# A change to a kernel

A Trainium2 kernel in raw Bass. Each change is traced through the code before it is run; then its result is given, and at the end why.

## The inputs

The reference program's inputs, by name, type and shape:

~~~text
L0_attn_resid_pre: float32 [2, 1024, 256]
L0_attn_W_Q: float32 [16, 256, 128]
L0_attn_W_K: float32 [16, 256, 128]
L0_attn_W_V: float32 [16, 256, 128]
L0_attn_W_O: float32 [16, 128, 256]
L0_attn_b_Q: float32 [16, 128]
L0_attn_b_K: float32 [16, 128]
L0_attn_b_V: float32 [16, 128]
L0_attn_b_O: float32 [256]
L0_ffn_lut: float32 [16]
L0_ffn_gate_idx: int32 [688, 256]
L0_ffn_up_idx: int32 [688, 256]
L0_ffn_down_idx: int32 [256, 688]
L1_attn_W_in: float32 [256, 768]
L1_attn_b_in: float32 [768]
L1_attn_W_out: float32 [256, 256]
L1_attn_b_out: float32 [256]
L1_attn_gamma: float32 [256]
L1_attn_beta: float32 [256]
L1_ffn_w_fc: float32 [640, 256]
L1_ffn_w_proj: float32 [256, 640]
~~~

## The kernel

This version passes the check below. Parts that the changes do not touch are left out, as marked.

~~~python
from contextlib import ExitStack
import concourse.bass as bass
from concourse import mybir
F32 = mybir.dt.float32
F32R = mybir.dt.float32r
I32 = mybir.dt.int32
ALU = mybir.AluOpType
ACT = mybir.ActivationFunctionType
AX = mybir.AxisListType
P = 128
B, S, D = 2, 1024, 256
T = B * S // P
KT = D // P
H, DH = 16, 128
CH = 512
EPS = 1e-5
SCALE = float(DH) ** -0.5
INTER = 688
IT = 6
# ... lines 20 to 24 left out
class Unit:
    def __init__(self, h, o):
        self.h, self.o = h, o
        self.batch = o % 2
    def __add__(self, d):
        return Unit(self.h, self.o + d)
    def exists(self):
        return not isinstance(self.h, int) or 0 <= 2 * self.h + self.o < 2 * H
    def count(self, n, k):
        return self.h * (2 * n) + (n * self.o + k)
    def head(self, d=0):
        return self.h + (self.o // 2 + d)
    def has_head(self, d=0):
        return not isinstance(self.h, int) or 0 <= self.head(d) < H
def wait(eng, sem, value):
    if not isinstance(value, int) or value > 0:
        eng.wait_ge(sem, value)
def split_products(pe, out, parts, **flags):
    n = len(parts)
    for i, (whi, wlo, xhi, xlo) in enumerate(parts):
        pe.matmul(out, whi, xhi, start=(i == 0), stop=False, **flags)
        pe.matmul(out, whi, xlo, start=False, stop=False, **flags)
        last = pe.matmul(out, wlo, xhi, start=False, stop=(i == n - 1), **flags)
    return last
def front_block(nc, x, idx, lut, b_o, ident_d, acc, xt_hi, xt_lo, ident, load_first_head):
# ... lines 50 to 52 left out
    WCOLS = 2 * WG + IT * D
    with ExitStack() as ctx:
        def sb(name, shape, dt=F32):
            return ctx.enter_context(nc.sbuf_tensor(name, shape, dt))
        def pb(name, shape):
            return ctx.enter_context(nc.psum_tensor(name, shape, F32))
        def sem(name):
            return ctx.enter_context(nc.semaphore(name))
# ... lines 61 to 73 left out
        w_hi = sb("f_w_hi", [P, WCOLS], F32R)
        w_lo = sb("f_w_lo", [P, WCOLS], F32R)
# ... lines 76 to 80 left out
        up = [pb(f"f_up{i}", [P, CH]) for i in range(2)]
# ... lines 82 to 102 left out
        whi_done = sem("f_whi_done")
        wlo_done = sem("f_wlo_done")
# ... lines 105 to 214 left out
        def _(dve):
# ... lines 216 to 227 left out
            dve.tensor_tensor(dlut[:, :], lut_sb[:, :].rearrange("p (j two) -> p j two", two=2)[:, :, 1],
                              lut_sb[:, :].rearrange("p (j two) -> p j two", two=2)[:, :, 0],
                              ALU.subtract).then_inc(dlut_done, 1)
            for g in range(G):
# ... lines 232 to 235 left out
                last.then_inc(stats_done, 1)
                dve.wait_ge(stats_done, 2 * g + 1)
                for t in ts:
                    last = dve.bn_aggr(mv[:, t, :], stats[:, t, :])
                last.then_inc(stats_done, 1)
                dve.wait_ge(stats_done, 2 * g + 2)
                dve.tensor_scalar(veps[:, g * TG:(g + 1) * TG], mv[:, g * TG:(g + 1) * TG, 1], EPS, None,
                                  ALU.add).then_inc(var_done, 1)
            for g in range(G):
# ... lines 245 to 248 left out
                for t in range(g * TG, (g + 1) * TG):
                    last = dve.tensor_scalar(xn[:, t, :], acc[:, t, :], mv[:, t, 0:1], rstd[:, t:t + 1],
                                             ALU.subtract, ALU.mult)
                last.then_inc(xn_done, 1)
            def hidden(c, i):
# ... lines 254 to 258 left out
                dve.tensor_tensor(h32[0:m, i % 2, :], up[i % 2][0:m, :], sg[0:m, i % 2, :],
                                  ALU.mult).then_inc(h_done, 1)
            def add_down(c):
# ... lines 262 to 265 left out
                dve.tensor_tensor(t, t, down[:, :, 0:D], ALU.add).then_inc(acc_done, 1)
            bits(0)
            for m, (off, cols) in enumerate(PIECES):
                if m + 1 < len(PIECES):
                    bits(m + 1)
                for n in range(KT * m, KT * (m + 1) if m < G else 0):
                    g, kt = n // KT, n % KT
                    dve.wait_ge(xt_hi_done, n + 1)
                    dve.tensor_tensor(xt_lo[:, kt, g * CH:(g + 1) * CH], xtb[n % 4][:, :],
                                      xt_hi[:, kt, g * CH:(g + 1) * CH].bitcast(F32),
                                      ALU.subtract).then_inc(xt_lo_done, 1)
# ... lines 277 to 296 left out
        def _(pe):
            pe.wait_ge(ident_in, 16)
            for n in range(G * KT):
# ... lines 300 to 303 left out
                for t in range(TG):
                    last = pe.transpose(xtb[n % 4][:, t * P:(t + 1) * P],
                                        xn[:, g * TG + t, kt * P:(kt + 1) * P], ident[:, :])
                last.then_inc(xt_tr, 1)
# ... lines 308 to 312 left out
            def down_products(c, i):
                m = ISIZE[i]
                pe.wait_ge(wlo_done, 8 + -(-(i + 1) * 4 // IT))
                pe.wait_ge(hlo_done, c * IT + i + 1)
                for t in range(TG):
# ... lines 318 to 321 left out
                    last = pe.matmul(o, lo, wd_hi[0:m, i, :], start=False, stop=(i == IT - 1))
                last.then_inc(down_step, 1)
            for c in range(0, G):
                xs = [(xt_hi[:, kt, bass.ds(c * CH, CH)], xt_lo[:, kt, bass.ds(c * CH, CH)])
                      for kt in range(KT)]
                for i in range(IT):
                    cols = slice(IOFF[i], IOFF[i] + ISIZE[i])
                    if i % (IT // 2) == 0:
                        pe.wait_ge(wlo_done, 4 if i == 0 else 8)
# ... lines 331 to 335 left out
                    split_products(pe, up[i % 2][0:ISIZE[i], :],
                                   [(wu_hi[:, kt, cols], wu_lo[:, kt, cols], *xs[kt]) for kt in range(KT)]
                                   ).then_inc(up_done, 1)
                pe.wait_ge(acc_done, c)
# ... lines 340 to 365 stand in the diff
        rot_a = sb("a_rot_a", [P, 2, CH])
# ... lines 367 to 376 stand in the diff
        den_eps = sb("a_den_eps", [P, 2, QT])
        rec = sb("a_rec", [P, 2, QT])
        wt = [sb("a_wt0", [P, QT // 2, CH]), sb("a_wt1", [P, QT, CH])]
        z_hi = sb("a_z_hi", [P, S], F32R)
        z_lo = sb("a_z_lo", [P, S], F32R)
        scores = [ctx.enter_context(nc.psum_tensor(f"a_scores{i}", [P, S], F32)) for i in range(2)]
        banks = [ctx.enter_context(nc.psum_tensor(f"a_bank{i}", [P, CH], F32)) for i in range(4)]
        whi_done = sem("a_whi_done")
        wlo_done = sem("a_wlo_done")
        wohi_done = sem("a_wohi_done")
        wolo_done = sem("a_wolo_done")
        proj_done = sem("a_proj_done")
        rot_done = sem("a_rot_done")
# ... lines 390 to 397 stand in the diff
        mask_done = sem("a_mask_done")
        max_done = sem("a_max_done")
        nmax_done = sem("a_nmax_done")
        exp_done = sem("a_exp_done")
        mult_done = sem("a_mult_done")
        sum_done = sem("a_sum_done")
        tr_done = sem("a_tr_done")
        wt_done = sem("a_wt_done")
        dene_done = sem("a_dene_done")
        rec_done = sem("a_rec_done")
        pv_done = sem("a_pv_done")
        zhi_done = sem("a_zhi_done")
# ... lines 410 to 415 stand in the diff
            x, d = next((x, d) for x, (kind0, d, k0) in enumerate(JOBS) if (kind0, k0) == (kind, k))
            return w + -d, x
        def place(w, kind, k):
            slot, x = turn(w, kind, k)
            return banks[(slot.o % 2 * len(JOBS) + x) % 4]
        def take_bank(pe, w, kind, k):
            slot, x = turn(w, kind, k)
            y = x - 4
# ... lines 424 to 442 stand in the diff
                        pe.wait_ge(acc_done, b.count(4, k0 + 1))
                    break
                y -= 4
            return place(w, kind, k)
        block = ctx.enter_context(nc.Block())
# ... lines 448 to 456 stand in the diff
                             ).then_inc(raw_o_in, 16)
            def slot(u):
                if u.o % 2 == 0 and u.exists() and not (isinstance(u.h, int) and u.head() == 0):
# ... lines 460 to 465 stand in the diff
            for h in range(1, H - 1):
                slot(Unit(h, 0))
                slot(Unit(h, 1))
            slot(Unit(H - 1, 0))
            slot(Unit(H - 1, 1))
            slot(Unit(H, 0))
        @block.scalar
        def _(act):
            def qk_hi_of(n):
                act.wait_ge(raw_in, n * 16 + 16)
# ... lines 476 to 484 stand in the diff
            def slot(u):
# ... lines 486 to 499 stand in the diff
                    if w.batch and w.exists() and w.has_head(1):
                        act.wait_ge(out_done, w.count(4, 4))
                        o_hi_of(w.head(1))
                def sign(d, j):
                    w = u + d
                    if not w.exists():
                        return
                    act.wait_ge(scores_done, w.count(8, j + 1))
                    before = w if j >= 4 else w + -1
# ... lines 509 to 522 stand in the diff
                    w = u + d
# ... lines 524 to 530 stand in the diff
                    if not w.exists():
                        return
                    mat, c = (KMAT, QMAT)[m % 2], m // 2
                    act.wait_ge(rotsum_done, w.count(4, m + 1))
                    if (w + -2).exists():
# ... lines 536 to 561 stand in the diff
                        return
                    act.wait_ge(pv_done, w.count(2, c + 1))
                    if (w + -1).exists():
                        act.wait_ge(out_done, (w + -1).count(4, 2 * c + 2))
# ... lines 566 to 576 stand in the diff
            slot(Unit(0, -1))
            slot(Unit(0, 0))
            slot(Unit(0, 1))
            for h in range(1, H - 1):
# ... lines 581 to 583 left out
            slot(Unit(H - 1, 1))
            slot(Unit(H, 0))
        @block.gpsimd
        def _(pool):
            def qkv_lo_of(a, b, done):
                pool.wait_ge(whi_done, done)
# ... lines 590 to 595 stand in the diff
                                   ALU.subtract).then_inc(wolo_done, 1)
            def slot(u):
                def weights_qk_lo(d):
# ... lines 599 to 608 stand in the diff
                        o_lo_of(w.head(1))
                def mask(d, j):
                    w = u + d
# ... lines 612 to 626 stand in the diff
                        return
                    pool.wait_ge(rot_done, w.count(4, m + 1))
                    pool.tensor_tensor(rot_a[:, m % 2, :], rot_a[:, m % 2, :], rot_b[:, m % 2, :],
                                       ALU.add).then_inc(rotsum_done, 1)
                def qk_lower(d, m):
# ... lines 632 to 634 left out
                    mat, c = (KMAT, QMAT)[m % 2], m // 2
                    pool.wait_ge(qkhi_done, w.count(4, m + 1))
                    r = slice(c * CH, (c + 1) * CH)
# ... lines 638 to 650 stand in the diff
            slot(Unit(0, 0))
            slot(Unit(0, 1))
            for h in range(1, H - 1):
                slot(Unit(h, 0))
                slot(Unit(h, 1))
            slot(Unit(H - 1, 0))
# ... lines 657 to 659 left out
        def _(dve):
            def slot(u):
                def magnitudes(d, j):
                    w = u + d
                    if not w.exists():
                        return
# ... lines 666 to 673 stand in the diff
                    w = u + d
                    if not w.exists():
                        return
                    dve.wait_ge(max_done, w.count(8, j + 1))
                    dve.tensor_scalar(nmax[:, w.batch, j:j + 1], top[:, w.batch, j:j + 1], -1.0, None,
                                      ALU.mult).then_inc(nmax_done, 1)
                def rotate(d, m):
                    w = u + d
# ... lines 682 to 688 stand in the diff
                    ps = place(w, "proj", m)
                    r = slice(c * CH, (c + 1) * CH)
                    dve.scalar_tensor_tensor(out=rot_a[:, m % 2, :], in0=ps[:, :], scalar=bias[:, mat:mat + 1],
                                             in1=cos[:, r], op0=ALU.add, op1=ALU.mult)
                    for a, b in ((0, 64), (64, 0)):
                        last = dve.scalar_tensor_tensor(
# ... lines 695 to 697 left out
                    last.then_inc(rot_done, 1)
                def weights_t(d, job):
                    w = u + d
                    if not w.exists():
                        return
                    t = tile_of(job)
                    half, col = t // 4, t % 4 * P
                    a = 4 * (job - TJ[t])
                    b = min(a + 4, t + 1)
                    dve.wait_ge(tr_done, w.count(12, job + 1))
                    if (w + -1).exists():
# ... lines 709 to 714 stand in the diff
                        return
                    dve.wait_ge(sum_done, w.count(8, 4 * c + 4))
                    t = slice(4 * c, 4 * c + 4)
                    dve.tensor_scalar(den_eps[:, w.batch, t], den[:, w.batch, t], 1e-6, None,
                                      ALU.add).then_inc(dene_done, 1)
                    dve.wait_ge(dene_done, w.count(2, c + 1))
                    dve.reciprocal(rec[:, w.batch, t], den_eps[:, w.batch, t]).then_inc(rec_done, 1)
                def z_lower(d, c):
# ... lines 723 to 727 left out
                    dve.tensor_tensor(z_lo[:, r], place(w, "pv", c)[:, :], z_hi[:, r].bitcast(F32),
                                      ALU.subtract).then_inc(zlo_done, 1)
                def add_out(d, q):
                    w = u + d
                    if not w.exists():
                        return
                    dve.wait_ge(out_done, w.count(4, q + 1))
                    if (w + -1).exists():
                        dve.wait_ge(acc_done, (w + -1).count(4, q + 1))
                    dve.wait_ge(rec_done, w.count(2, q // 2 + 1))
                    for i in range(2):
                        t = 2 * q + i
                        rows = acc[:, w.batch * QT + t, :]
                        last = dve.scalar_tensor_tensor(
                            out=rows, in0=place(w, "out", q)[:, i * D:(i + 1) * D],
                            scalar=rec[:, w.batch, t:t + 1], in1=rows, op0=ALU.mult, op1=ALU.add)
# ... lines 744 to 757 stand in the diff
            for h in range(1, H - 1):
                slot(Unit(h, 0))
                slot(Unit(h, 1))
            slot(Unit(H - 1, 0))
            slot(Unit(H - 1, 1))
            slot(Unit(H, 0))
        @block.tensor
        def _(pe):
            def slot(u):
                def score(d, j):
                    w = u + d
                    if not w.exists():
                        return
                    pe.wait_ge(qklo_done, w.count(4, 2 if j < 4 else 4))
                    if j >= 2 or (w + -1).exists():
                        pe.wait_ge(max_done, w.count(8, j - 1))
                    q = slice(j * P, (j + 1) * P)
                    q_hi, q_lo = qk_hi[:, w.batch, QMAT, q], qk_lo[:, w.batch, QMAT, q]
                    for a in range(0, (j + 1) * P, CH):
                        r = slice(a, min(a + CH, (j + 1) * P))
                        last = split_products(pe, scores[j % 2][:, r],
                                              [(q_hi, q_lo, qk_hi[:, w.batch, KMAT, r],
                                                qk_lo[:, w.batch, KMAT, r])])
                    last.then_inc(scores_done, 1)
                def project(d, m):
# ... lines 783 to 791 stand in the diff
                                   [(w_hi[:, mat, kt, :], w_lo[:, mat, kt, :], xt_hi[:, kt, r], xt_lo[:, kt, r])
                                    for kt in range(KT)]).then_inc(proj_done, 1)
                def transposes(d, job):
                    w = u + d
                    if not w.exists():
                        return
                    t = tile_of(job)
                    pe.wait_ge(mult_done, w.count(8, t + 1))
                    a = 4 * (job - TJ[t])
# ... lines 801 to 833 stand in the diff
                        return
                    pe.wait_ge(zlo_done, w.count(2, q // 2 + 1))
                    pe.wait_ge(wolo_done, w.head() + 1)
                    bank = take_bank(pe, w, "out", q)
                    for i in range(2):
                        r = slice((2 * q + i) * P, (2 * q + i + 1) * P)
                        o = bank[:, i * D:(i + 1) * D]
                        pe.matmul(o, z_hi[:, r], wo_hi[:, :], start=True, stop=False)
                        pe.matmul(o, z_hi[:, r], wo_lo[:, :], start=False, stop=False)
                        last = pe.matmul(o, z_lo[:, r], wo_hi[:, :], start=False, stop=True)
                    last.then_inc(out_done, 1)
                project(1, K0); transposes(-1, 8); value_product(-1, 0, 0); transposes(-1, 9)
# ... lines 846 to 855 stand in the diff
            for h in range(1, H - 1):
                slot(Unit(h, 0))
                slot(Unit(h, 1))
            slot(Unit(H - 1, 0))
            slot(Unit(H - 1, 1))
            slot(Unit(H, 0))
def back_block(nc, w_in_d, b_q_d, b_kv_d, w_out_d, b_out_d, gb_d, w_fc_d, w_proj_d, cos_d, sin_d, out,
# ... lines 863 to 865 left out
    TB = S // P
    R = D // 4
    NW = HID * D
    with ExitStack() as ctx:
        def sb(name, shape, dt=F32):
            return ctx.enter_context(nc.sbuf_tensor(name, shape, dt))
        def pb(name, shape):
            return ctx.enter_context(nc.psum_tensor(name, shape, F32))
        def sem(name):
            return ctx.enter_context(nc.semaphore(name))
# ... lines 876 to 891 left out
        cos = sb("b_cos", [P, TB, R])
        sin = sb("b_sin", [P, TB, R])
# ... lines 894 to 934 left out
        tr_done = sem("b_tr_done")
# ... lines 936 to 1117 left out
        def _(dve):
# ... lines 1119 to 1241 left out
            def add_output(n):
# ... lines 1243 to 1245 left out
                dve.tensor_tensor(t, t, kvb[n % 2][:, :].rearrange("p (t n) -> p t n", t=2),
                                  ALU.add).then_inc(out_done, 1)
# ... lines 1248 to 1262 left out
        def _(pe):
            for which, done in ((0, norm1), (1, norm2)):
                for g in range(G):
                    pe.wait_ge(done, g + 1)
                    for kt in range(KT):
# ... lines 1268 to 1270 left out
                        for t in range(TG):
                            last = pe.transpose(fcb[n % 4][:, t * P:(t + 1) * P],
                                                xn[:, g * TG + t, kt * P:(kt + 1) * P], ident[:, :])
                        last.then_inc(tr_done, 1)
            def column_gate(b):
# ... lines 1276 to 1279 left out
                for half in range(KT):
                    for t in range(TB):
                        last = pe.matmul(small[:, 4 + KT * b + half:5 + KT * b + half],
                                         kvs[b][:, t, half * P:(half + 1) * P], inv[:, t:t + 1],
                                         start=(t == 0), stop=(t == TB - 1))
                last.then_inc(a_done, 1)
# ... lines 1286 to 1312 left out
            def hidden(n):
# ... lines 1314 to 1317 left out
                for kt in range(KT):
                    w = w_fc[:, kt, i * P:(i + 1) * P]
                    pe.matmul(fcb[n % 4][:, :], w, xt_hi[:, kt, r], start=(kt == 0), stop=False)
                    last = pe.matmul(fcb[n % 4][:, :], w, xt_lo[:, kt, r], start=False,
                                     stop=(kt == KT - 1))
                last.then_inc(fc_done, 1)
            def outputs(g):
                pe.wait_ge(wal_done, g // 2 + 1)
                pe.wait_ge(ql_done, KT * (g + 1))
                for k in range(2):
                    if g:
                        pe.wait_ge(out_done, 2 * g + k - 1)
                    for i in range(2):
# ... lines 1331 to 1339 left out
                        for j in range(HT):
                            s = slice(t * P, (t + 1) * P)
                            pe.matmul(o, hts_hi[g % 2][:, j, s], w_proj[:, j, :], start=False, stop=False)
                            last = pe.matmul(o, hts_lo[g % 2][:, j, s], w_proj[:, j, :], start=False,
                                             stop=(j == HT - 1))
                    last.then_inc(y_done, 1)
# ... lines 1346 to 1359 left out
def build(nc, x, w_qkv, w_o, b_o, lut, idx, w_in, b_q, b_kv, w_out, b_out, gb, w_fc, w_proj,
          ident_d, tri_d, cos_t, sin_t, cos_r, sin_r, out):
    with ExitStack() as ctx:
        def sb(name, shape, dt=F32):
            return ctx.enter_context(nc.sbuf_tensor(name, shape, dt))
# ... lines 1365 to 1370 stand in the diff
                return ahead.enter_context(nc.sbuf_tensor(name, shape, F32))
            raw = ahead_sb("a_raw", [P, RAW])
            raw_o = ahead_sb("a_raw_o", [P, D])
            tri = ahead_sb("a_tri", [P, P])
            cos = ahead_sb("a_cos", [P, S])
            sin = ahead_sb("a_sin", [P, S])
# ... lines 1377 to 1380 left out
            def load_first_head(sp):
                sp.dma_start(raw[:, :], w_qkv[0]).then_inc(raw_in, 16)
                sp.dma_start(raw_o[:, :], w_o[0]).then_inc(raw_o_in, 16)
                sp.dma_start(tri[:, :], tri_d).then_inc(tri_in, 16)
# ... lines 1385 to 1391 stand in the diff
def kernel(**inputs):
# ... lines 1393 to 1408 left out
    w_qkv = _np.pad(_np.concatenate([w3, b3], -1), ((0, 1), (0, 0), (0, 0)))
# ... lines 1410 to 1420 left out
    cos, sin = _np.cos(angle).astype(f32), _np.sin(angle).astype(f32)
# ... lines 1422 to 1447 left out
        args.append(nc.dram_tensor(name, v.shape, _mybir.dt.from_np(v.dtype), kind="ExternalInput").ap())
# ... lines 1449 to 1452 left out
~~~

## The check

Each version is built for the chip and then run in the instruction-level simulator with its race detector on. The run must end, and the outputs must be finite and agree with the reference within bounds. A version can fail by a data race, a semaphore race, a deadlock, NaN or inf, wrong values, a read of memory that it has not written, or a refusal by the build. The simulator fills memory that was never written with NaN and refuses most reads of bytes that still belong to an earlier tile. The race detector takes semaphore waits and drains, with what follows from them, as order. Queue order serves between TensorE's matmuls and transposes, except in the row-tile case below; on another engine it does not order a compute instruction's write after an earlier compute instruction's read, whatever the distance. It also counts as data races, when nothing orders them, two engines on one PSUM bank and 32-partition quadrant, reads included; two matmuls from different row tiles of one tiling mode into one bank and quadrant; and two Pool instructions in which different Q7 cores both read or both write the same 16 partitions, the cores being counted from each operand's start partition. A wait on an engine's compute instruction covers its earlier compute instructions. Most reads of SBUF or PSUM bytes last written under another tensor's name are refused, padding included.

## Change 1, to the kernel above

~~~diff
--- before.py
+++ after.py
@@ -340,26 +340,30 @@
                 for i in range(IT):
                     down_products(c, i)
 RAW = 3 * KT * DH + 3
-def heads_block(nc, w_qkv, w_o, acc, xt_hi, xt_lo, ident, raw, raw_o, tri, cos, sin,
+def heads_block(nc, w_qkv, w_o, acc, xt_hi, xt_lo, ident, raw, raw_o, tri, cos, sin, bv_rows,
                 raw_in, raw_o_in, tri_in, tables_in):
     QT = S // P
-    K0, Q0, K1, Q1, V0, V1 = range(6)
+    K0, Q0, K1, Q1 = range(4)
     KMAT, QMAT = 0, 1
     MQKV = KT * DH
     TJ = [0, 1, 2, 3, 4, 6, 8, 10, 12]
     JOBS = [("proj", 1, K0), ("tr", -1, 8), ("pv", -1, 0), ("tr", -1, 9), ("proj", 1, Q0),
             ("tr", -1, 10), ("tr", -1, 11), ("proj", 1, K1), ("proj", 1, Q1), ("tr", 0, 0),
-            ("pv", -1, 1), ("tr", 0, 1), ("tr", 0, 2), ("proj", 1, V0), ("tr", 0, 3),
-            ("out", -1, 0), ("out", -1, 1), ("tr", 0, 4), ("vtr", 1, 0), ("proj", 1, V1),
-            ("tr", 0, 5), ("out", -1, 2), ("tr", 0, 6), ("vtr", 1, 1), ("out", -1, 3),
+            ("pv", -1, 1), ("tr", 0, 1), ("tr", 0, 2), ("val", 0, 0), ("tr", 0, 3),
+            ("out", -1, 0), ("out", -1, 1), ("tr", 0, 4), ("val", 0, 1),
+            ("tr", 0, 5), ("out", -1, 2), ("tr", 0, 6), ("out", -1, 3),
             ("tr", 0, 7)]
     with ExitStack() as ctx:
         def sb(name, shape, dt=F32):
             return ctx.enter_context(nc.sbuf_tensor(name, shape, dt))
         def sem(name):
             return ctx.enter_context(nc.semaphore(name))
-        w_hi = sb("a_w_hi", [P, 3, KT, DH], F32R)
-        w_lo = sb("a_w_lo", [P, 3, KT, DH], F32R)
+        w_hi = sb("a_w_hi", [P, 2, KT, DH], F32R)
+        w_lo = sb("a_w_lo", [P, 2, KT, DH], F32R)
+        raw_v = sb("a_raw_v", [P, 2, KT, DH])
+        wv_hi = sb("a_wv_hi", [P, 2, KT, 2, DH], F32R)
+        wv_lo = sb("a_wv_lo", [P, 2, KT, 2, DH], F32R)
+        bv = sb("a_bv", [P, 2, 2 * DH])
         wo_hi = sb("a_wo_hi", [P, D], F32R)
         wo_lo = sb("a_wo_lo", [P, D], F32R)
         bias = sb("a_bias", [P, 3])
@@ -367,10 +371,11 @@
         rot_b = sb("a_rot_b", [P, 2, CH])
         qk_hi = sb("a_qk_hi", [P, 2, 2, S], F32R)
         qk_lo = sb("a_qk_lo", [P, 2, 2, S], F32R)
-        vt = sb("a_vt", [P, 2, CH])
-        v = sb("a_v", [P, 2, QT, DH])
-        e = sb("a_e", [P, 4, S])
-        g = sb("a_g", [P, 4, S])
+        v = [sb(f"a_v{i}", [P, QT, 2 * DH]) for i in range(3)]
+        e_all = sb("a_e", [P, 26 * P])
+        g_all = sb("a_g", [P, 26 * P])
+        e, g = ([t[:, (5 * i + i * (i - 1) // 2) * P:(5 * (i + 1) + i * (i + 1) // 2) * P] for i in range(4)]
+                for t in (e_all, g_all))
         top = sb("a_top", [P, 2, QT])
         nmax = sb("a_nmax", [P, 2, QT])
         den = sb("a_den", [P, 2, QT])
@@ -390,8 +395,13 @@
         rotsum_done = sem("a_rotsum_done")
         qkhi_done = sem("a_qkhi_done")
         qklo_done = sem("a_qklo_done")
-        vt_done = sem("a_vt_done")
-        vtr_done = sem("a_vtr_done")
+        bv_out = sem("a_bv_out")
+        bv_in = [sem("a_bv_in0"), sem("a_bv_in1")]
+        rawv_in = sem("a_rawv_in")
+        wvhi_done = sem("a_wvhi_done")
+        wvlo_done = sem("a_wvlo_done")
+        val_done = sem("a_val_done")
+        wta_done = sem("a_wta_done")
         v_done = sem("a_v_done")
         scores_done = sem("a_scores_done")
         sign_done = sem("a_sign_done")
@@ -410,6 +420,18 @@
         zlo_done = sem("a_zlo_done")
         out_done = sem("a_out_done")
         acc_done = sem("a_acc_done")
+        TR_ACT = [6, 10]
+        TR_DVE = [j for j in range(TJ[QT]) if j not in TR_ACT]
+        def has_values(slot):
+            return 0 <= 2 * slot.h + slot.o + 2 < 2 * H
+        def values_of(slot, k):
+            n = 2 * slot.h + slot.o + 2
+            return n // 2, 2 * (n % 2) + k
+        def values_index(w):
+            return 2 * (w.head() // 2) + w.batch
+        def wait_weights_t(eng, w, jobs):
+            wait(eng, wt_done, w.count(len(TR_DVE), sum(j < jobs for j in TR_DVE)))
+            wait(eng, wta_done, w.count(len(TR_ACT), sum(j < jobs for j in TR_ACT)))
         def tile_of(job):
             return max(t for t in range(QT) if TJ[t] <= job)
         def turn(w, kind, k):
@@ -424,19 +446,21 @@
             while True:
                 if y < 0:
                     slot, y = slot + -1, y + len(JOBS)
-                if isinstance(w.h, int) and 2 * slot.h + slot.o < -1:
+                if isinstance(w.h, int) and 2 * slot.h + slot.o < -2:
                     break
                 kind0, d0, k0 = JOBS[y]
                 b = slot + d0
-                if b.exists():
-                    if kind0 == "proj" and k0 < V0:
+                if kind0 == "val" and has_values(slot):
+                    q, job = values_of(slot, k0)
+                    pe.wait_ge(v_done, 4 * q + job + 1)
+                    break
+                if kind0 != "val" and b.exists():
+                    if kind0 == "proj":
                         pe.wait_ge(rot_done, b.count(4, k0 + 1))
-                    elif kind0 == "proj":
-                        pe.wait_ge(vt_done, b.count(2, k0 - V0 + 1))
-                    elif kind0 == "vtr":
-                        pe.wait_ge(v_done, b.count(2, k0 + 1))
+                    elif kind0 == "tr" and k0 in TR_ACT:
+                        pe.wait_ge(wta_done, b.count(len(TR_ACT), TR_ACT.index(k0) + 1))
                     elif kind0 == "tr":
-                        pe.wait_ge(wt_done, b.count(12, k0 + 1))
+                        pe.wait_ge(wt_done, b.count(len(TR_DVE), TR_DVE.index(k0) + 1))
                     elif kind0 == "pv":
                         pe.wait_ge(zlo_done, b.count(2, k0 + 1))
                     else:
@@ -448,9 +472,23 @@
         @block.sync
         def _(sp):
             def load_qkv(n):
-                wait(sp, wlo_done, n * 2)
+                wait(sp, wlo_done, n)
+                wait(sp, whi_done, n * 2)
                 sp.dma_start(raw[:, :], w_qkv[bass.ds(n, 1), :, :].rearrange("o p c -> p (o c)")
                              ).then_inc(raw_in, 16)
+            def load_v(p):
+                wait(sp, wvlo_done, p)
+                for i in range(2):
+                    sp.dma_start(raw_v[:, i, :, :].rearrange("p k n -> p (k n)"),
+                                 w_qkv[2 * p + i, :, 2 * MQKV:3 * MQKV]).then_inc(rawv_in, 16)
+                if p == 0:
+                    sp.dma_start(bv_rows, w_qkv[0:H, :, 3 * MQKV + 2],
+                                 allow_slow_non_contiguous=True).then_inc(bv_out, 16)
+                    sp.wait_ge(bv_out, 16)
+                if p >= 2:
+                    sp.wait_ge(v_done, 8 * (p - 1))
+                sp.dma_start(bv[:, p % 2, :], bv_rows[2 * p:2 * p + 2, :].rearrange("h n -> (h n)")
+                             .partition_broadcast(P)).then_inc(bv_in[p % 2], 16)
             def load_o(n):
                 wait(sp, wolo_done, n)
                 sp.dma_start(raw_o[:, :], w_o[bass.ds(n, 1), :, :].rearrange("o p c -> p (o c)")
@@ -460,6 +498,11 @@
                     load_o(u.head())
                 if u.o % 2 and u.has_head(2):
                     load_qkv(u.head(2))
+                n = 2 * u.h + u.o
+                if n % 4 == 3 and n // 4 + 2 < H // 2:
+                    load_v(n // 4 + 2)
+            load_v(0)
+            slot(Unit(0, -2))
             slot(Unit(0, -1))
             slot(Unit(0, 0))
             slot(Unit(0, 1))
@@ -476,9 +519,13 @@
                 act.activation(w_hi[:, 0:2, :, :], raw[:, 0:2 * MQKV].rearrange(
                     "p (m k n) -> p m k n", m=2, k=KT), ACT.Copy).then_inc(whi_done, 1)
             def v_hi_of():
-                act.activation(bias[:, :], raw[:, 3 * MQKV:RAW], ACT.Copy)
-                act.activation(w_hi[:, 2, :, :], raw[:, 2 * MQKV:3 * MQKV].rearrange(
-                    "p (k n) -> p k n", k=KT), ACT.Copy).then_inc(whi_done, 1)
+                act.activation(bias[:, :], raw[:, 3 * MQKV:RAW], ACT.Copy).then_inc(whi_done, 1)
+            def values_hi_of(p):
+                act.wait_ge(rawv_in, 32 * (p + 1))
+                if p >= 2:
+                    act.wait_ge(val_done, 8 * (p - 1))
+                act.activation(wv_hi[:, p % 2, :, :, :], raw_v[:, :, :, :].rearrange("p h k n -> p k h n"),
+                               ACT.Copy).then_inc(wvhi_done, 1)
             def o_hi_of(n):
                 act.wait_ge(raw_o_in, n * 16 + 16)
                 act.activation(wo_hi[:, :], raw_o[:, :], ACT.Copy).then_inc(wohi_done, 1)
@@ -486,14 +533,12 @@
                 def weights_qk_hi(d):
                     w = u + d
                     if w.batch and w.exists() and w.has_head(1):
-                        act.wait_ge(proj_done, w.count(6, Q1 + 1))
+                        act.wait_ge(proj_done, w.count(4, Q1 + 1))
                         qk_hi_of(w.head(1))
                 def weights_v_hi(d):
                     w = u + d
                     if w.batch and w.exists() and w.has_head(1):
-                        act.wait_ge(proj_done, w.count(6, V1 + 1))
                         act.wait_ge(rot_done, w.count(4, 4))
-                        act.wait_ge(vt_done, w.count(2, 2))
                         v_hi_of()
                 def weights_o_hi(d):
                     w = u + d
@@ -509,14 +554,14 @@
                     if before.exists():
                         act.wait_ge(sum_done, w.count(8, j - 3))
                         act.wait_ge(tr_done, before.count(12, TJ[(j - 4) % 8 + 1]))
-                    act.activation(g[:, j % 4, 0:(j + 1) * P], scores[j % 2][:, 0:(j + 1) * P],
+                    act.activation(g[j % 4][:, 0:(j + 1) * P], scores[j % 2][:, 0:(j + 1) * P],
                                    ACT.Sign).then_inc(sign_done, 1)
                 def exp(d, t):
                     w = u + d
                     if not w.exists():
                         return
                     act.wait_ge(nmax_done, w.count(8, t + 1))
-                    r = e[:, t % 4, 0:(t + 1) * P]
+                    r = e[t % 4][:, 0:(t + 1) * P]
                     act.activation(r, r, ACT.Exp, bias=nmax[:, w.batch, t:t + 1],
                                    scale=1.0).then_inc(exp_done, 1)
                 def total(d, t):
@@ -524,7 +569,7 @@
                     if not w.exists():
                         return
                     act.wait_ge(mult_done, w.count(8, t + 1))
-                    act.activation(e[:, t % 4, 0:(t + 1) * P], g[:, t % 4, 0:(t + 1) * P], ACT.Abs,
+                    act.activation(e[t % 4][:, 0:(t + 1) * P], g[t % 4][:, 0:(t + 1) * P], ACT.Abs,
                                    accum_out=den[:, w.batch, t:t + 1]).then_inc(sum_done, 1)
                 def qk_upper(d, m):
                     w = u + d
@@ -536,26 +581,23 @@
                         act.wait_ge(scores_done, (w + -2).count(8, 8))
                     act.activation(qk_hi[:, w.batch, mat, c * CH:(c + 1) * CH], rot_a[:, m % 2, :],
                                    ACT.Copy).then_inc(qkhi_done, 1)
-                def values_t(d, c):
-                    w = u + d
-                    if not w.exists():
-                        return
-                    act.wait_ge(proj_done, w.count(6, V0 + c + 1))
-                    act.wait_ge(whi_done, w.head() * 2 + 2)
+                def weights_values_hi():
+                    n = 2 * u.h + u.o
+                    if n >= 0 and n % 4 == 0 and n // 4 + 1 < H // 2:
+                        values_hi_of(n // 4 + 1)
+                def weights_t(d, job):
+                    w = u + d
+                    if not w.exists():
+                        return
+                    t = tile_of(job)
+                    half, col = t // 4, t % 4 * P
+                    a = 4 * (job - TJ[t])
+                    b = min(a + 4, t + 1)
+                    act.wait_ge(tr_done, w.count(12, job + 1))
                     if (w + -1).exists():
-                        act.wait_ge(vtr_done, (w + -1).count(2, c + 1))
-                    act.activation(vt[:, c, :], place(w, "proj", V0 + c)[:, :], ACT.Identity,
-                                   bias=bias[:, 2:3]).then_inc(vt_done, 1)
-                def values(d, c):
-                    w = u + d
-                    if not w.exists():
-                        return
-                    act.wait_ge(vtr_done, w.count(2, c + 1))
-                    if (w + -2).exists():
-                        act.wait_ge(pv_done, (w + -2).count(2, 2))
-                    act.activation(v[:, w.batch, 4 * c:4 * c + 4, :],
-                                   place(w, "vtr", c)[:, :].rearrange("p (k n) -> p k n", k=4),
-                                   ACT.Copy).then_inc(v_done, 1)
+                        act.wait_ge(pv_done, (w + -1).count(2, half + 1))
+                    src = place(w, "tr", job)[:, 0:(b - a) * P].rearrange("p (k n) -> p k n", n=P)
+                    act.activation(wt[half][:, a:b, col:col + P], src, ACT.Copy).then_inc(wta_done, 1)
                 def z_upper(d, c):
                     w = u + d
                     if not w.exists():
@@ -566,11 +608,13 @@
                     act.activation(z_hi[:, c * CH:(c + 1) * CH], place(w, "pv", c)[:, :],
                                    ACT.Copy).then_inc(zhi_done, 1)
                 total(-1, 6); weights_o_hi(-2); sign(0, 1); total(-1, 7); z_upper(-1, 0); exp(0, 0)
-                sign(0, 2); qk_upper(1, 0); sign(0, 3); exp(0, 1); total(0, 0); sign(0, 4)
+                sign(0, 2); qk_upper(1, 0); sign(0, 3); weights_t(-1, 10); exp(0, 1); total(0, 0); sign(0, 4)
                 exp(0, 2); qk_upper(1, 1); exp(0, 3); total(0, 1); sign(0, 5); total(0, 2); exp(0, 4)
-                z_upper(-1, 1); sign(0, 6); exp(0, 5); total(0, 3); weights_qk_hi(1); values_t(1, 0)
-                sign(0, 7); exp(0, 6); values(1, 0); qk_upper(1, 2); values_t(1, 1); total(0, 4)
-                sign(1, 0); weights_v_hi(1); values(1, 1); exp(0, 7); total(0, 5); qk_upper(1, 3)
+                z_upper(-1, 1); sign(0, 6); exp(0, 5); total(0, 3); weights_qk_hi(1); weights_values_hi()
+                sign(0, 7); exp(0, 6); qk_upper(1, 2); total(0, 4)
+                sign(1, 0); weights_v_hi(1); exp(0, 7); total(0, 5); weights_t(0, 6); qk_upper(1, 3)
+            values_hi_of(0)
+            slot(Unit(0, -2))
             qk_hi_of(0)
             v_hi_of()
             o_hi_of(0)
@@ -590,6 +634,10 @@
                 pool.tensor_tensor(w_lo[:, a:b, :, :],
                                    raw[:, a * MQKV:b * MQKV].rearrange("p (m k n) -> p m k n", m=b - a, k=KT),
                                    w_hi[:, a:b, :, :].bitcast(F32), ALU.subtract).then_inc(wlo_done, 1)
+            def values_lo_of(p):
+                pool.wait_ge(wvhi_done, p + 1)
+                pool.tensor_tensor(wv_lo[:, p % 2, :, :, :], raw_v[:, :, :, :].rearrange("p h k n -> p k h n"),
+                                   wv_hi[:, p % 2, :, :, :].bitcast(F32), ALU.subtract).then_inc(wvlo_done, 1)
             def o_lo_of(n):
                 pool.wait_ge(wohi_done, n + 1)
                 pool.tensor_tensor(wo_lo[:, :], raw_o[:, :], wo_hi[:, :].bitcast(F32),
@@ -599,10 +647,10 @@
                     w = u + d
                     if w.batch and w.exists() and w.has_head(1):
                         qkv_lo_of(0, 2, w.head(1) * 2 + 1)
-                def weights_v_lo(d):
-                    w = u + d
-                    if w.batch and w.exists() and w.has_head(1):
-                        qkv_lo_of(2, 3, w.head(1) * 2 + 2)
+                def weights_values_lo():
+                    n = 2 * u.h + u.o
+                    if n >= 0 and n % 4 == 0 and n // 4 + 1 < H // 2:
+                        values_lo_of(n // 4 + 1)
                 def weights_o_lo(d):
                     w = u + d
                     if w.batch and w.exists() and w.has_head(1):
@@ -612,15 +660,15 @@
                     if not w.exists():
                         return
                     pool.wait_ge(sign_done, w.count(8, j + 1))
-                    a = g[:, j % 4, j * P:(j + 1) * P]
+                    a = g[j % 4][:, j * P:(j + 1) * P]
                     pool.tensor_tensor(a, a, tri[:, :], ALU.mult).then_inc(mask_done, 1)
                 def mult(d, t):
                     w = u + d
                     if not w.exists():
                         return
                     pool.wait_ge(exp_done, w.count(8, t + 1))
-                    a = g[:, t % 4, 0:(t + 1) * P]
-                    pool.tensor_tensor(a, a, e[:, t % 4, 0:(t + 1) * P], ALU.mult).then_inc(mult_done, 1)
+                    a = g[t % 4][:, 0:(t + 1) * P]
+                    pool.tensor_tensor(a, a, e[t % 4][:, 0:(t + 1) * P], ALU.mult).then_inc(mult_done, 1)
                 def rotation_sum(d, m):
                     w = u + d
                     if not w.exists():
@@ -638,13 +686,14 @@
                     pool.tensor_tensor(qk_lo[:, w.batch, mat, r], rot_a[:, m % 2, :],
                                        qk_hi[:, w.batch, mat, r].bitcast(F32),
                                        ALU.subtract).then_inc(qklo_done, 1)
-                mask(0, 1); weights_o_lo(-2); rotation_sum(1, 0); mask(0, 2); weights_v_lo(0)
+                mask(0, 1); weights_o_lo(-2); rotation_sum(1, 0); mask(0, 2)
                 mult(0, 0); qk_lower(1, 0); mask(0, 3); mult(0, 1); rotation_sum(1, 1); mask(0, 4)
                 rotation_sum(1, 2); qk_lower(1, 1); mult(0, 2); mask(0, 5); mult(0, 3); mult(0, 4)
-                mask(0, 6); mult(0, 5); weights_qk_lo(1); mask(0, 7); rotation_sum(1, 3); mult(0, 6)
+                mask(0, 6); mult(0, 5); weights_qk_lo(1); mask(0, 7); weights_values_lo(); rotation_sum(1, 3); mult(0, 6)
                 mask(1, 0); qk_lower(1, 2); mult(0, 7); qk_lower(1, 3)
+            values_lo_of(0)
+            slot(Unit(0, -2))
             qkv_lo_of(0, 2, 1)
-            qkv_lo_of(2, 3, 2)
             o_lo_of(0)
             pool.wait_ge(tri_in, 16)
             slot(Unit(0, -1))
@@ -666,8 +715,8 @@
                     dve.wait_ge(mask_done, w.count(8, j + 1))
                     if j >= 4 or (w + -1).exists():
                         dve.wait_ge(sum_done, w.count(8, j - 3))
-                    dve.tensor_tensor_reduce(e[:, j % 4, 0:(j + 1) * P], scores[j % 2][:, 0:(j + 1) * P],
-                                             g[:, j % 4, 0:(j + 1) * P], SCALE, 0.0, ALU.mult, ALU.max,
+                    dve.tensor_tensor_reduce(e[j % 4][:, 0:(j + 1) * P], scores[j % 2][:, 0:(j + 1) * P],
+                                             g[j % 4][:, 0:(j + 1) * P], SCALE, 0.0, ALU.mult, ALU.max,
                                              top[:, w.batch, j:j + 1]
                                              ).wait_op(tables_in, 32, "sem-ge").then_inc(max_done, 1)
                 def negate(d, j):
@@ -682,7 +731,7 @@
                     if not w.exists():
                         return
                     mat, c = (KMAT, QMAT)[m % 2], m // 2
-                    dve.wait_ge(proj_done, w.count(6, m + 1))
+                    dve.wait_ge(proj_done, w.count(4, m + 1))
                     dve.wait_ge(whi_done, w.head() * 2 + 2)
                     if m >= 2 or (w + -1).exists():
                         dve.wait_ge(qklo_done, w.count(4, m - 1))
@@ -709,6 +758,19 @@
                         dve.wait_ge(pv_done, (w + -1).count(2, half + 1))
                     src = place(w, "tr", job)[:, 0:(b - a) * P].rearrange("p (k n) -> p k n", n=P)
                     dve.tensor_copy(wt[half][:, a:b, col:col + P], src).then_inc(wt_done, 1)
+                def values(k):
+                    if not has_values(u):
+                        return
+                    q, job = values_of(u, k)
+                    dve.wait_ge(val_done, 4 * q + job + 1)
+                    dve.wait_ge(bv_in[q // 2 % 2], 16 * (q // 4 + 1))
+                    if q >= 3:
+                        p, batch = (q - 3) // 2, (q - 3) % 2
+                        dve.wait_ge(pv_done, Unit(2 * p + 1, batch).count(2, 2))
+                    src = place(u, "val", k)[:, :].rearrange("p (t n) -> p t n", t=2)
+                    dve.tensor_tensor(v[q % 3][:, 2 * job:2 * job + 2, :], src,
+                                      bv[:, q // 2 % 2, :].unsqueeze(1).to_broadcast([P, 2, 2 * DH]),
+                                      ALU.add).then_inc(v_done, 1)
                 def reciprocals(d, c):
                     w = u + d
                     if not w.exists():
@@ -744,14 +806,15 @@
                     last.then_inc(acc_done, 1)
                 weights_t(-1, 7); magnitudes(0, 0); rotate(1, K0); negate(0, 0); weights_t(-1, 8)
                 z_lower(-1, 0); weights_t(-1, 9); magnitudes(0, 1); rotate(1, Q0); negate(0, 1)
-                reciprocals(-1, 1); magnitudes(0, 2); weights_t(-1, 10); weights_t(-1, 11)
+                reciprocals(-1, 1); magnitudes(0, 2); weights_t(-1, 11)
                 negate(0, 2); rotate(1, K1); magnitudes(0, 3); magnitudes(0, 4); negate(0, 3)
                 rotate(1, Q1); weights_t(0, 0); negate(0, 4)
                 magnitudes(0, 5); weights_t(0, 1); negate(0, 5); z_lower(-1, 1); weights_t(0, 2)
-                weights_t(0, 3); magnitudes(0, 6); add_out(-1, 0); negate(0, 6); reciprocals(0, 0)
-                add_out(-1, 1); weights_t(0, 4); magnitudes(0, 7); weights_t(0, 5); add_out(-1, 2)
-                weights_t(0, 6); negate(0, 7); add_out(-1, 3)
+                values(0); weights_t(0, 3); magnitudes(0, 6); add_out(-1, 0); negate(0, 6); reciprocals(0, 0)
+                add_out(-1, 1); weights_t(0, 4); magnitudes(0, 7); values(1); weights_t(0, 5); add_out(-1, 2)
+                negate(0, 7); add_out(-1, 3)
             dve.wait_ge(tables_in, 32)
+            slot(Unit(0, -2))
             slot(Unit(0, -1))
             slot(Unit(0, 0))
             slot(Unit(0, 1))
@@ -783,9 +846,8 @@
                     w = u + d
                     if not w.exists():
                         return
-                    mat = (KMAT, QMAT, KMAT, QMAT, 2, 2)[m]
-                    c = m // 2 if m < V0 else m - V0
-                    pe.wait_ge(wlo_done, w.head() * 2 + (2 if m >= V0 else 1))
+                    mat, c = (KMAT, QMAT)[m % 2], m // 2
+                    pe.wait_ge(wlo_done, w.head() + 1)
                     bank = take_bank(pe, w, "proj", m)
                     r = slice(w.batch * S + c * CH, w.batch * S + (c + 1) * CH)
                     split_products(pe, bank[:, :],
@@ -801,33 +863,37 @@
                     bank = take_bank(pe, w, "tr", job)
                     for k in range(a, min(a + 4, t + 1)):
                         last = pe.transpose(bank[:, (k - a) * P:(k - a + 1) * P],
-                                            g[:, t % 4, k * P:(k + 1) * P], ident[:, :])
+                                            g[t % 4][:, k * P:(k + 1) * P], ident[:, :])
                     last.then_inc(tr_done, 1)
                 def value_product(d, c, part):
                     w = u + d
                     if not w.exists():
                         return
-                    pe.wait_ge(v_done, w.count(2, part + 1))
+                    q = values_index(w)
+                    pe.wait_ge(v_done, 4 * q + 2 * part + 2)
                     if part == 0:
-                        pe.wait_ge(wt_done, w.count(12, TJ[4 * c + 4]))
+                        wait_weights_t(pe, w, TJ[4 * c + 4])
                         take_bank(pe, w, "pv", c)
                     bank = place(w, "pv", c)
                     for k in range(4 * part, 4 * part + 4):
                         a = max(k - 4 * c, 0) * P
-                        last = pe.matmul(bank[:, a:CH], v[:, w.batch, k, :], wt[c][:, k, a:CH],
+                        last = pe.matmul(bank[:, a:CH], v[q % 3][:, k, w.head() % 2 * DH:(w.head() % 2 + 1) * DH], wt[c][:, k, a:CH],
                                          start=(k == 0), stop=(k == 4 * c + 3))
                     if part == c:
                         last.then_inc(pv_done, 1)
-                def values_transpose(d, c):
-                    w = u + d
-                    if not w.exists():
-                        return
-                    pe.wait_ge(vt_done, w.count(2, c + 1))
-                    bank = take_bank(pe, w, "vtr", c)
-                    for k in range(4):
-                        last = pe.transpose(bank[:, k * P:(k + 1) * P], vt[:, c, k * P:(k + 1) * P],
-                                            ident[:, :])
-                    last.then_inc(vtr_done, 1)
+                def values(k):
+                    if not has_values(u):
+                        return
+                    q, job = values_of(u, k)
+                    p, batch = q // 2, q % 2
+                    pe.wait_ge(wvlo_done, p + 1)
+                    bank = take_bank(pe, u, "val", k)
+                    for i in range(2):
+                        r = slice(batch * S + (2 * job + i) * P, batch * S + (2 * job + i + 1) * P)
+                        last = split_products(pe, bank[:, i * 2 * DH:(i + 1) * 2 * DH],
+                                              [(xt_hi[:, kt, r], xt_lo[:, kt, r], wv_hi[:, p % 2, kt, :, :],
+                                                wv_lo[:, p % 2, kt, :, :]) for kt in range(KT)])
+                    last.then_inc(val_done, 1)
                 def output(d, q):
                     w = u + d
                     if not w.exists():
@@ -846,10 +912,11 @@
                 project(1, Q0); score(0, 2); transposes(-1, 10); transposes(-1, 11); project(1, K1)
                 score(0, 3); project(1, Q1); score(0, 4); transposes(0, 0); value_product(-1, 1, 0)
                 transposes(0, 1); score(0, 5); value_product(-1, 1, 1); score(0, 6); transposes(0, 2)
-                project(1, V0); transposes(0, 3); output(-1, 0); score(0, 7); output(-1, 1)
-                transposes(0, 4); values_transpose(1, 0); project(1, V1); score(1, 0); transposes(0, 5)
-                output(-1, 2); transposes(0, 6); score(1, 1); values_transpose(1, 1); output(-1, 3)
+                values(0); transposes(0, 3); output(-1, 0); score(0, 7); output(-1, 1)
+                transposes(0, 4); values(1); score(1, 0); transposes(0, 5)
+                output(-1, 2); transposes(0, 6); score(1, 1); output(-1, 3)
                 transposes(0, 7)
+            slot(Unit(0, -2))
             slot(Unit(0, -1))
             slot(Unit(0, 0))
             slot(Unit(0, 1))
@@ -1365,6 +1432,7 @@
         acc = sb("acc", [P, T, D])
         xt_hi = sb("xt_hi", [P, KT, B * S], F32R)
         xt_lo = sb("xt_lo", [P, KT, B * S], F32R)
+        bv_rows = nc.dram_tensor("bv_rows", [H, DH], F32, kind="Internal").ap()
         ident = sb("ident", [P, P])
         with ExitStack() as ahead:
             def ahead_sb(name, shape):
@@ -1385,7 +1453,7 @@
                 sp.dma_start(cos[:, :], cos_t).then_inc(tables_in, 16)
                 sp.dma_start(sin[:, :], sin_t).then_inc(tables_in, 16)
             front_block(nc, x, idx, lut, b_o, ident_d, acc, xt_hi, xt_lo, ident, load_first_head)
-            heads_block(nc, w_qkv, w_o, acc, xt_hi, xt_lo, ident, raw, raw_o, tri, cos, sin,
+            heads_block(nc, w_qkv, w_o, acc, xt_hi, xt_lo, ident, raw, raw_o, tri, cos, sin, bv_rows,
                         raw_in, raw_o_in, tri_in, tables_in)
         back_block(nc, w_in, b_q, b_kv, w_out, b_out, gb, w_fc, w_proj, cos_r, sin_r, out,
                    acc, xt_hi, xt_lo, ident)
~~~

### Trace

1. The hunks in order.
- Header: K0..Q1 only. JOBS loses V0, V1 and vtr and gains ("val",0,0) and ("val",0,1). w_hi/w_lo drop to two matrices. raw_v, wv_hi, wv_lo and bv are new.
- Buffers: v becomes three tiles [P, 8, 256], vt goes, and e/g become slices of [P, 26*P].
- Semaphores: vt_done and vtr_done go. bv_out, bv_in[2], rawv_in, wvhi_done, wvlo_done, val_done and wta_done come.
- Helpers: TR_ACT, TR_DVE, has_values, values_of, values_index, wait_weights_t, new take_bank branches.
- sync: load_qkv waits, load_v, slot(0,-2).
- scalar: values_hi_of, weights_t for jobs 6 and 10, slices of e/g.
- gpsimd: values_lo_of replaces weights_v_lo.
- vector: values(k), two weights_t removed.
- tensor: values(k), value_product on the new v, values_transpose removed.
- build: the DRAM tensor bv_rows.

2. Does it fit? Outer: acc 16384, xt_hi and xt_lo 32768, ident 512, giving 49664. Ahead: 3084+1024+512+4096+4096 = 12812. Heads: w 4096, raw_v 2048, wv 8192, bv 2048, wo 2048, bias 12, rot 8192, qk 32768, v 24576, e+g 26624, five small 320, wt 24576, z 8192, giving 143692. The sum is 206168 bytes. The Trainium skill's SBUF page gives about 208 KiB usable, so about 6,600 bytes remain. PSUM stays at 4+4 banks.

3. Are the e/g slices wide enough? Starts are 0, 5, 11, 18 tiles and ends 5, 11, 18, 26, so widths are 5, 6, 7, 8. Tiles j = 4..7 need j+1 = 5..8. They fit and are disjoint. Each tensor keeps one name, and the j%4 reuse waits are untouched.

4. Banks. JOBS now has 24 entries: 0 K0, 1 tr8, 2 pv0, 3 tr9, 4 Q0, 5 tr10, 6 tr11, 7 K1, 8 Q1, 9 tr0, 10 pv1, 11 tr1, 12 tr2, 13 val0, 14 tr3, 15 out0, 16 out1, 17 tr4, 18 val1, 19 tr5, 20 out2, 21 tr6, 22 out3, 23 tr7. Since 24%4 = 0, the bank is x%4 in every slot. The printed PE calls follow this order.
val0 (bank 1) waits for tr0 by wt_done; val1 (bank 2) for tr3. tr4 waits for v_done of val0, out3 for that of val1. In slot -1, val0 steps back 9, 5, 1, none existing, then slot -2's 21, 17, 13 and waits v_done >= 1, matching q=0, job 0. In slot 0, tr0 reaches slot -1's val0 and waits 3. The stop below -2 suits the new first slot. After slot 29 has_values is false and the search goes on back.

5. Is v ready and not overwritten early? values_of at slot n gives q=(n+2)//2, job=2*((n+2)%2)+k. Pair p, batch 0 is made in slots 4p-2 and 4p-1 and read in 4p+1 and 4p+3; batch 1 is made in 4p and 4p+1 and read in 4p+2 and 4p+4. value_product waits `4 * q + 2 * part + 2`: jobs 0,1 hold tiles 0..3 and jobs 2,3 tiles 4..7.
For reuse, q=3 waits pv_done of Unit(1,0), count 2*2+0+2 = 6. That product runs in slot 3 and the write is in slot 4. q=4 waits for Unit(1,1), slot 4, before slot 6. q=15 waits for Unit(13,0), slot 27, before slot 28. These close.

6. Weights for V. load_v(p) is issued at slot 4p-5 (p=1 at -1, p=7 at 23), values_hi_of(p) at 4p-4 and the matmuls from 4p-2. rawv_in gets 2*16 per pair, and ACT waits 32*(p+1), the full total, so a part count cannot pass. The next pair's DMAs wait wvlo_done p, which follows ACT's read by wvhi_done and Pool's own read. Overwriting wv_hi[p%2] waits val_done 8*(p-1), pairs 0..p-2; wv_lo inherits that through wvhi_done. PE waits wvlo_done p+1, which also covers wv_hi.

7. Bias. bv_rows[h,n] is column 3*256+2 = 770 of w_qkv, the third bias that `bias[:, 2:3]` carried before. The DRAM read follows `sp.wait_ge(bv_out, 16)`. bv_in[p%2] reaches 16*(p//2+1), equal to `16 * (q // 4 + 1)`. Reload at p=2 waits v_done 8, all of pair 0, so neither the bytes nor the semaphore has two DMAs in flight. The broadcast repeats only the source, which the DMA page of the Trainium skill allows.

8. Old raw and bias traffic. wlo_done is now one per head, whi_done still two, from qk_hi_of and v_hi_of. load_qkv(n) waits n and 2n, so the bias read of raw is covered now that Pool's later subtraction is gone. project waits head+1 of wlo_done; rotate waits head*2+2 of whi_done; bias is rewritten after rot_done of all four rotations, its only remaining readers. w_hi is rewritten after proj_done count 4.

9. Split transposes. DVE jobs per unit are 0-5, 7, 8, 9, 11, ten increments in that order; ACT 6 and 10. For c=1 the waits are 10 and 2; for c=0, 4 and the previous units' ACT total. ACT weights_t waits tr_done and pv_done of the previous unit before writing half 1. Tiles 5 and 7 use distinct columns, so the two engines do not overlap.

10. Could the new queue positions deadlock? ACT weights_t(-1,10) follows sign(0,3), which needs score 3; PE issues that before tr0, the first to wait for job 10. sign(0,3) itself needs tr11, whose bank waits for z_lower(-1,0), earlier on DVE. ACT weights_t(0,6) waits for PE tr6, behind values(1), score(1,0), tr5 and out2. These need mult 4, mult 5, DVE values and acc, none of them qk_upper(1,3), the next ACT call. exp(0,7) before it needs negate(0,7), behind DVE values(1), tr5 and out2, all earlier than tr6 on PE. DVE values(0) sits after weights_t(0,2), as val0 follows tr2. Pool's values_lo wait is met by ACT before sign(0,7)'s successors. On sync, every load waits on work of earlier slots.

11. Start-up. In slot -2 all units are absent for d = -2..1; only values(0) and values(1) run, after the preludes of load_v(0), values_hi_of(0), values_lo_of(0). Pool needs no raw before that. Nothing reads v, bv or wv earlier.

12. Operands. Stationary xt slices are 128 columns, moving wv is [P,2,128], 256 contiguous elements, into 256 columns of one bank. The two start groups in a bank run one after the other, so the bit clearing described by the Trainium skill's PSUM page harms no open group. DVE adds one PSUM and one SBUF input, ACT copies PSUM to SBUF, Pool touches SBUF only. The moving operand is 3-D where the output is 2-D; element counts agree, but the shape test of matmul is not printed.

13. The riskiest new access is the write of v[q % 3] while an older pair is being read; `dve.wait_ge(pv_done, Unit(2 * p + 1, batch).count(2, 2))` closes it. Remaining doubt lies in unprinted builder checks and slim space. A pass is forecast.

Verdict before the run: it passes the check (chance of passing: 80 in 100).

### Result

The version passed the check. It also gave the right result on a Trainium2 chip.

## Why change 1 passed

A near version failed with a data race:

~~~text
RaceCondition: Single-core race (core 0)
WRITE(a_raw_v) without proper synchronization with prior op WRITE(a_raw_v) that updates a_rawv_in to 48, but this WRITE only waited on a_rawv_in >= 32. Both are SDMA packets (numbered per (queue, engine) ring, over the whole run, in the order their producers registered them): prior is packets on HWDGE queue of SP (qSPDynamicHW) engines 0,1,2,3,4,5,6,7,8,9,10,11,12,13,14,15 (#15 on engine 0); current is packets on HWDGE queue of SP (qSPDynamicHW) engines 0,1,2,3,4,5,6,7,8,9,10,11,12,13,14,15 (#19 on engine 0): same ring (engine 0), but no packet from #15 up to (not including) #19 carries DMB or [cut]
[cut]
~~~

From that version to this one:

~~~diff
--- before.py
+++ after.py
@@ -397,5 +397,5 @@
         qklo_done = sem("a_qklo_done")
         bv_out = sem("a_bv_out")
-        bv_in = sem("a_bv_in")
+        bv_in = [sem("a_bv_in0"), sem("a_bv_in1")]
         rawv_in = sem("a_rawv_in")
         wvhi_done = sem("a_wvhi_done")
@@ -489,5 +489,5 @@
                     sp.wait_ge(v_done, 8 * (p - 1))
                 sp.dma_start(bv[:, p % 2, :], bv_rows[2 * p:2 * p + 2, :].rearrange("h n -> (h n)")
-                             .partition_broadcast(P)).then_inc(bv_in, 16)
+                             .partition_broadcast(P)).then_inc(bv_in[p % 2], 16)
             def load_o(n):
                 wait(sp, wolo_done, n)
@@ -504,5 +504,4 @@
             load_v(0)
             slot(Unit(0, -2))
-            load_v(1)
             slot(Unit(0, -1))
             slot(Unit(0, 0))
@@ -765,5 +764,5 @@
                     q, job = values_of(u, k)
                     dve.wait_ge(val_done, 4 * q + job + 1)
-                    dve.wait_ge(bv_in, 16 * (q // 2 + 1))
+                    dve.wait_ge(bv_in[q // 2 % 2], 16 * (q // 4 + 1))
                     if q >= 3:
                         p, batch = (q - 3) // 2, (q - 3) % 2
~~~

The easiest place to break is reuse of the single staging tensor `raw_v`. The version holds because each pair is loaded exactly once, and each load after the first starts behind `wait(sp, wvlo_done, p)`. The count p on `wvlo_done` comes from Pool's subtraction for pair p - 1, which follows ACT's wait for 32 * p counts on `rawv_in`, so every earlier pair has landed and been read.

In `slot(Unit(0, -1))`, n = -1 gives n % 4 = 3 and n // 4 + 2 = 1, so `load_v(n // 4 + 2)` already loads pair 1. The near version also called `load_v(1)` just before that slot. Pair 0 brought `rawv_in` to 32, and the extra call's first DMA brought it to 48. The slot's own call then waited for `wvlo_done` 1 again, already met and proving only 32. That is the message's pair: a write to `a_raw_v` beside a prior write that updates `a_rawv_in` to 48, with only 32 waited for. Removing the extra call removes it.

The rule is in the message: a wait orders only the increments it proves, and for two writes sharing the SP ring is not enough. The Trainium skill's DMA page agrees that a shared queue does not order two writes. By the code, the extra 32 counts would also have let ACT's later waits pass early (not run).

The trace in hindsight. The forecast was right. Step 6 decided it: "load_v(p) is issued at slot 4p-5 (p=1 at -1" finds the single issue, and `wvlo_done` p the order between loads.

Step 9 gives a false reason: "Tiles 5 and 7 use distinct columns, so the two engines do not overlap". ACT's job 6 and DVE's job 7 are both tile 5, in the same columns; ACT's job 10 and DVE's job 11 are both tile 7. They are kept apart by `a:b`: 0:4 against 4:6, and 0:4 against 4:8.

The pass settles step 12's doubt on the matmul operand shapes and step 13's on builder checks and space.

To carry over. When a pipelined load is issued from a slot schedule with prologue slots, evaluate the slot condition at the negative indices. Check that no explicit prologue call issues the same load again behind a wait that is already met.
